# A change to a kernel

A Trainium2 kernel in raw Bass. Each change is traced through the code before it is run; then its result is given, and at the end why.

## The inputs

From the reference program:

~~~python
kernel_name = 'mk_gnn_preln_d1_gnn_r8_f63f50'
~~~

The reference program's inputs, by name, type and shape:

~~~text
x: float32 [12500, 64]
src: int32 [400000]
dst: int32 [400000]
edge_attr_3: float32 [400000, 3]
L0_gnn_W_node: float32 [3, 64, 64]
L0_gnn_W_e1: float32 [3, 3, 64]
L0_gnn_b_e1: float32 [3, 64]
L0_gnn_W_e2: float32 [3, 64, 64]
L0_gnn_b_e2: float32 [3, 64]
L0_gnn_Wa1: float32 [3, 131, 64]
L0_gnn_ba1: float32 [3, 64]
L0_gnn_Wa2: float32 [3, 64, 1]
L0_gnn_ba2: float32 [3, 1]
L0_gnn_bias: float32 [3, 64]
L0_gnn_ln_g: float32 [3, 64]
L0_gnn_ln_b: float32 [3, 64]
~~~

## The kernel

This version passes the check below. Parts that the changes do not touch are left out, as marked.

~~~python
from contextlib import ExitStack
import numpy as np
import concourse.bass as bass
from concourse import mybir
F32 = mybir.dt.float32
BF16 = mybir.dt.bfloat16
I32 = mybir.dt.int32
I16 = mybir.dt.int16
ALU = mybir.AluOpType
ACT = mybir.ActivationFunctionType
AX = mybir.AxisListType
P = 128
TILES = 5
EDGES = P * TILES
WIN = 32
WIN_BITS = 5
PARTS = 3
PICK = PARTS * WIN
TERMS = 6
SLOTS = 4
AHEAD = SLOTS - 1
GB = 7
LB = 2
# ... lines 24 to 28 left out
NUMBERS = 6
PREP = 12
BEYOND_STEPS = 9
def gnn_kernel(nc, x, src_t, dst_t, dst, eattr_t, w_node, w_node_t, w_e1, b_e1, w_e2, b_e2,
               wa1, ba1, wa2, ba2, bias, ln_g, ln_b, ident, ones, window_row, part_mask, ones_bf, first_node, out):
    N, C = x.shape
    L = w_node.shape[0]
    E = dst.shape[0]
    S = E // EDGES
    ROUNDS = S // SLOTS
    T = E // P
    BLOCKS = -(-N // P)
    GROUPS = BLOCKS // GB
    LGROUPS = BLOCKS // LB
    ROWS = LB * P
    LATEST = latest(S, N)
    LOOPED = len(looped(S, N))
    NPAD = BLOCKS * P
    FULL = N // P
    REST = N - FULL * P
# ... lines 49 to 51 left out
    SP_ROWS = S // 5
# ... lines 53 to 55 left out
    A = eattr_t.shape[0]
    MSG = TILES * 3 * C
    ATTR = TERMS * A
    K = PICK + ATTR + PARTS
    BOTTOM = slice(PICK, P)
    SPLIT = 625 if (A * E // P) % 625 == 0 else A * E // P // 15
    SPLITS = A * E // P // SPLIT
    assert SPLITS * SPLIT * P == A * E and 6 * SPLIT <= SLOTS * MSG and K <= P and PICK % 32 == 0
    ctx = ExitStack()
    with ctx:
        sb = lambda name, shape, dt=F32: ctx.enter_context(nc.sbuf_tensor(name, shape, dt))
        ps = lambda name, shape: ctx.enter_context(nc.psum_tensor(name, shape, F32))
        sem = lambda name: ctx.enter_context(nc.semaphore(name))
        dram = lambda name, shape, dt=F32: nc.dram_tensor(name, shape, dt, kind="Internal").ap()
        table = dram("gather_table", [2 * NPAD, 2 * C])
        ptable = dram("p_table", [L * NPAD, PARTS, C], BF16)
        attr_d = dram("attr_parts", [PARTS, A * E], BF16)
        rel_d = dram("dst_minus_base", [S, EDGES], I16)
        number_d = dram("supertile_numbers", [NUMBERS, S])
        acc = sb("acc", [P, max(NPAD, 8200 + T)])
        h = sb("h", [P, BLOCKS, C])
        src_all = sb("src_all", [P, T + AHEAD * TILES], I32)
# ... lines 78 to 84 left out
        idn = sb("idn", [P, P])
        iota_w = sb("iota_w", [P, WIN])
        pidx = sb("pidx", [P, 1])
        eps_c = sb("eps_c", [P, 1])
        wn = sb("wn", [C + 1, L, 3 * C])
        wnt = sb("wnt", [C, L, C])
        wab = sb("wab", [C, L, 2 * C])
        mask = sb("mask", [P, PARTS])
        wraw = sb("wraw", [P, L, 2 * C])
# ... lines 94 to 97 left out
        wo = sb("wo", [P, L, C])
        every = sb("every", [P, L, 4 * C + 3])
        ba2_all = sb("ba2_all", [P, L])
        cur = sb("cur", [P, 4 * C + 3])
        idx = sb("idx", [P, SLOTS, TILES], I32)
        msg_all = sb("msg_all", [P, SLOTS * TILES * 3 * C])
# ... lines 104 to 108 left out
        ain = msg_all[:, 0:2 * SPLIT].rearrange("p (u n) -> p u n", u=2)
# ... lines 110 to 119 left out
        hs = sb("hs", [P, 2, GB, C])
        hT = sb("hT", [C + 1, 2, GB * P])
        tabs = sb("tabs", [P, 2, GB, 3 * C])
        plow = sb("plow", [P, GB, C])
        pparts = sb("pparts", [P, 2, GB, PARTS, C], BF16)
        accs = sb("accs", [P, 2, ROWS])
        o1 = sb("o1", [P, GB, C])
        o2 = sb("o2", [P, GB, C])
        st = sb("st", [P, 4, GB])
        p1 = sb("p1", [P, 2, LB, C])
        p2 = sb("p2", [P, 2, LB, C])
        pst = sb("pst", [P, 2, 4, LB])
        zeros = sb("zeros", [P, ROWS])
        xg = sb("xg", [P, 2, LB, C])
        zr_ps = ps("zr_ps", [P, 4, 512])
# ... lines 135 to 140 stand in the diff
        s_base_w = sem("base_written")
        s_base_r = sem("base_read")
        s_prep = sem("dst_tables_ready")
# ... lines 144 to 150 stand in the diff
        s_zero = sem("acc_zeroed")
        s_hs = sem("h_staged")
        s_tr = sem("h_transposed")
        s_ht = sem("hT_ready")
        s_tab = sem("table_product_ready")
        s_tabs = sem("table_staged")
        s_pp = sem("p_split_step")
        s_ai = [sem(f"attributes_landed{u}") for u in range(2)]
        s_as_ = sem("attribute_split_step")
        s_ao = [sem(f"attribute_parts_written{u}") for u in range(2)]
        s_we = sem("edge_weights_step")
        s_wer = sem("edge_weights_laid_out")
        s_tw = [sem(f"table_written{u}") for u in range(2)]
        s_idx = sem("indices_laid_out")
        s_mark = sem("waits_passed")
        s_gat = [sem(f"gathered{k}") for k in range(SLOTS)]
        s_ld = [sem(f"edge_loads_landed{k}") for k in range(SLOTS)]
# ... lines 168 to 180 left out
        s_bs = sem("beyond_step")
        s_bi = sem("beyond_vector_step")
        s_as = sem("acc_staged")
        s_clear = sem("acc_group_cleared")
        s_up = sem("update_product_ready")
        s_ua = sem("update_step_a")
        s_var = sem("variance_ready")
        s_root = sem("root_ready")
        s_ub = sem("update_step_b")
# ... lines 190 to 193 left out
        s_lt = sem("new_tables_step")
        s_lw = [sem(f"new_tables_written{u}") for u in range(2)]
        s_xg = [sem(f"x_group_landed{u}") for u in range(2)]
        s_o = sem("output_group_ready")
        s_out = [sem(f"output_written{u}") for u in range(2)]
        s_blank = sem("odd_layers_table_blank")
        s_cur = sem(
"layer_constants_ready")
# ... lines 202 to 208 stand in the diff
            return l * S + s + (START + 1)
        def freed(l, s, ring):
            return l * S + s + (START + 1 - ring)
        def uses(l, i, k):
            return l * (ROUNDS + (k == 0)) + i
        def mark(eng):
            eng.sem_inc(s_mark, 1)
        def supertiles(eng, stages, nodes=()):
            last = S - 1 + max((lag for lag, _ in stages), default=0)
            def rounds(i, first):
                for k in range(SLOTS):
                    for lag, body in stages:
                        body(i + (k - lag) // SLOTS, i * SLOTS + (k - lag), (k - lag) % SLOTS)
# ... lines 222 to 230 left out
            per = STRIDE // SLOTS
            plain = min(LATEST * per, ROUNDS) if nodes else ROUNDS
            with eng.Fori(1, plain) as i:
                rounds(i, None)
            if nodes and LOOPED:
                with eng.Fori(LATEST, LATEST + LOOPED) as g:
                    for r in range(per):
                        rounds(g * per + r, (g, r))
            for n in range(ROUNDS * SLOTS, last + 1):
                for lag, body in stages:
                    if n - lag < S:
                        body((n - lag) // SLOTS, n - lag, (n - lag) % SLOTS)
            turns = sorted((STRIDE * (e // 2 * 2) + at + e % 2, e, order) for e in range(len(AFTER))
# ... lines 244 to 249 stand in the diff
            return l * LGROUPS + q + (1 - u)
        def composite(l):
            return upd_ps[0:C, l // 2, (l % 2) * 2 * C:(l % 2 + 1) * 2 * C]
        def update_bank(u):
            return (upd_ps, out_ps)[u][:, 0, :]
        def transpose_bank(u):
            return (upd_ps, out_ps)[u][0:C, 1, 0:ROWS]
        def acc_group(q):
            return acc[:, bass.ds(q * ROWS, ROWS)]
        def h_group(q):
            return h[:, bass.ds(q * LB, LB), :]
        def beyond(eng, l, body):
            mark(eng)
# ... lines 263 to 275 left out
        def tab_view():
            return zr_ps[:, :, :].rearrange("p b (u f) -> p (b u) f", u=2)
# ... lines 278 to 281 left out
        def dst_flat(): return acc[0:SP_ROWS, 0:5 * EDGES].bitcast(I32)
        def st_rel(): return acc[0:SP_ROWS, 3200:3200 + 5 * EDGES // 2].bitcast(I16)
        def number(r): return acc[0:SP_ROWS, 4800:4800 + NUMBERS * 5].rearrange("p (r n) -> p r n", n=5)[:, r, :]
        def numbers(): return acc[0:SP_ROWS, 4800:4800 + NUMBERS * 5].rearrange("p (r n) -> p r n", n=5)
        def st_base(): return acc[0:SP_ROWS, 4840:4845]
        def st_top(): return acc[0:SP_ROWS, 4845:4850]
        def st_first(): return acc[0:SP_ROWS, 4850:4855]
        def st_next(): return acc[0:SP_ROWS, 4855:4860]
        def off_all(): return acc[:, 5000:5000 + S]
        def number_row(r): return acc[0:1, 5640 + (r - 2) * S:5640 + (r - 1) * S]
        def dst_cols(): return acc[:, 8200:8200 + T].bitcast(I32)
        wa2_c, bias_c, g_c, b_c = (cur[:, n * C:(n + 1) * C] for n in range(4))
# ... lines 294 to 347 stand in the diff
                    sp.dma_start(ain[:, 1 - u, :], flat_in[:, bass.ds(c * SPLIT + SPLIT, SPLIT)]).then_inc(s_ai[1 - u], 16)
# ... lines 349 to 370 stand in the diff
                for u in range(2):
                    sp.wait_ge(s_lw[u], l * TURNS[u] * 32 + 16)
                sp.wait_ge(s_acc, done(l, -1))
                mark(sp)
                attr_rows = attr_d.rearrange("t (a e) -> (t a) e", a=A)
                def loads(s, k, p_row, landed):
                    sp.dma_start(rel[k][:, :], rel_d[bass.ds(s, 1), :].to_broadcast([PICK, EDGES])).then_inc(landed, 16)
                    sp.dma_start(right[0:PICK, k, 0:C], ptable[bass.ds(p_row, WIN)].rearrange("n t c -> (n t) c")).then_inc(landed, 16)
                    at = PICK
                    for parts in range(PARTS, 0, -1):
                        sp.dma_start(left[k][at:at + parts * A, :],
                                     attr_rows[0:parts * A, bass.ds(s * EDGES, EDGES)]).then_inc(landed, 16)
                        at += parts * A
                def window(s, v, c):
                    node = sp.value_load(start_i[0:1, bass.ds(s, 1)], min_val=0, max_val=N + WIN)
                    sp.wait_ge(s_bs, c * BEYOND_STEPS + 1)
                    row_ = nc.s_assert_within(node + v * WIN + l * NPAD, 0, L * NPAD - WIN)
# ... lines 388 to 391 left out
                def step(i, s, k):
                    base = sp.value_load(base_i[0:1, bass.ds(s, 1)], min_val=0, max_val=N - 1)
                    sp.wait_ge(s_zr, freed(l, s, SLOTS))
# ... lines 395 to 399 left out
        def _(pool):
            pool.memset(wraw[:, :, :], 0.0)
            pool.memset(wn[:, :, :], 0.0)
            pool.memset(h[:, FULL, :], 0.0).then_inc(s_const, 1)
            pool.memset(src_all[:, T:], 0)
# ... lines 405 to 407 left out
            pool.memset(eps_c[:, :], EPS)
            for l in range(L):
                pool.memset(every[:, l, 4 * C + 1:4 * C + 2], 0.0 if l < L - 1 else -3.0e38)
                pool.memset(every[:, l, 4 * C + 2:4 * C + 3], float(l % 2 * NPAD))
            pool.iota(iota_w[:, :], pattern=[[1, WIN]], base=0, channel_multiplier=0,
                      allow_small_or_imprecise_dtypes=True).then_inc(s_const, 1)
            for u in range(2):
# ... lines 415 to 421 stand in the diff
                pool.tensor_tensor(low, whole, out_parts(0), ALU.subtract).then_inc(chain, 1)
                pool.wait_ge(chain, n + 2)
                mark(pool)
                pool.tensor_copy(out_parts(1), low).then_inc(chain, 1)
                pool.wait_ge(chain, n + 3)
                pool.tensor_tensor(out_parts(2), low, out_parts(1), ALU.subtract).then_inc(chain, 1)
            def split_chunk(c, i, u):
                pool.wait_ge(s_ai[u], 16 * i + 16)
                pool.wait_ge(s_ao[u], 16 * i + 16)
                pool.wait_ge(s_as_, 4 * c + 1)
                mark(pool)
                split(lambda t: apart[:, u, t, :], ain[:, u, :], alow[:, :], s_as_, 4 * c + 1)
            with pool.Fori(0, SPLITS // 2) as c2:
                for u in range(2):
                    split_chunk(c2 * 2 + u, c2, u)
            split_chunk(SPLITS - 1, SPLITS // 2, 0)
# ... lines 438 to 451 stand in the diff
            with pool.Fori(0, L) as l:
                for u in range(2):
                    pool.wait_ge(s_lw[u], l * TURNS[u] * 32 + 16)
                mark(pool)
                def gather(k, landed):
                    for j in range(TILES):
                        pool.indirect_dma_start(
                            out=msg[k][:, j, 0:2 * C], out_offset=None, in_=table,
                            in_offset=bass.IndirectOffsetOnAxis(ap=idx[:, k, j:j + 1], axis=0)).then_inc(landed, 16)
                def window(s, v, c):
                    pool.wait_ge(s_bs, c * BEYOND_STEPS + 2)
                    mark(pool)
# ... lines 464 to 466 left out
                def step(i, s, k):
                    pool.wait_ge(s_idx, l * COPIES + s + 1)
                    pool.wait_ge(s_sc, freed(l, s, SLOTS))
                    mark(pool)
                    gather(k, s_gat[k])
# ... lines 472 to 495 stand in the diff
                def index_rows(k, s):
                    return act.activation(idx[:, k, :], src_all[:, bass.ds(s * TILES, TILES)], ACT.Identity,
                                          bias=row_c)
                def window(s, v, c):
                    act.wait_ge(s_bs, c * BEYOND_STEPS + 1)
                    index_rows(0, s).then_inc(s_bs, 1)
                    act.wait_ge(s_bs, c * BEYOND_STEPS + 4)
                    act.activation(msg[0][:, :, 2 * C:3 * C], r_part(0), ACT.Relu).then_inc(s_bs, 1)
                    act.wait_ge(s_bs, c * BEYOND_STEPS + 6)
                    act.activation(a[:, 0, :], logit[:, 0, :], ACT.Sigmoid, bias=ba2_c).then_inc(s_bs, 1)
                beyond(act, l, window)
                act.wait_ge(s_bi, l + 1)
                def lay_out(i, s, k):
                    act.wait_ge(s_zsum, freed(l, s, SLOTS))
# ... lines 510 to 512 left out
                def take_r(i, s, k):
                    act.wait_ge(s_zr, done(l, s))
                    act.wait_ge(s_sc, freed(l, s, SLOTS))
                    act.activation(msg[k][:, :, 2 * C:3 * C], r_part(k % 2), ACT.Relu).then_inc(s_r, 1)
                def attention(i, s, k):
                    act.wait_ge(s_log, done(l, s))
                    act.wait_ge(s_ahot, freed(l, s, 2))
                    act.activation(a[:, k % 2, :], logit[:, k % 2, :], ACT.Sigmoid, bias=ba2_c).then_inc(s_a, 1)
# ... lines 521 to 523 left out
                def stage_acc(q, u, v, s):
                    act.wait_ge(s_acc, done(l, s))
                    act.wait_ge(s_up, group_freed(l, q, u))
                    act.copy(accs[:, u, :], acc_group(q)).then_inc(s_as, 1)
# ... lines 528 to 545 left out
                def take_hT(q, u, v, s):
                    with act.If(l < L - 1):
                        act.wait_ge(s_ltr, group_done(l, q))
                        act.wait_ge(s_ltp, group_freed(l, q, u))
                        act.copy(hT[0:C, u, 0:ROWS], transpose_bank(u)).then_inc(s_lht, 1)
                    act.nop()
                def store(q, u, v, s):
                    with act.If(l < L - 1):
                        rows = lambda t, row: t[bass.ds(row, ROWS)].rearrange("(b p) f -> p b f", p=P)
                        act.wait_ge(s_lt, (l * LGROUPS + q + 1) * TSTEPS + 1)
                        act.dma_start(rows(table, ((l + 1) & 1) * NPAD + q * ROWS), tabs[:, u, 0:LB, 0:2 * C]).then_inc(s_lw[u], 16)
                        act.dma_start(rows(ptable.rearrange("n t c -> n (t c)"),
                                           nc.s_assert_within(l * NPAD + (q * ROWS + NPAD), 0, L * NPAD - ROWS)),
                                      pparts[:, u, 0:LB, :, :].rearrange("p b t c -> p b (t c)")).then_inc(s_lw[u], 16)
                    act.nop()
                    with act.If(l > L - 2):
                        act.wait_ge(s_o, q + 2)
                        if isinstance(q, int) and q == LGROUPS - 1:
                            act.dma_start(out[FULL * P - P:FULL * P, :], tabs[:, u, 0, 0:C]).then_inc(s_out[u], 16)
                            act.dma_start(out[FULL * P:N, :], tabs[0:REST, u, 1, 0:C]).then_inc(s_out[u], 16)
                        else:
                            act.dma_start(out[bass.ds(q * ROWS, ROWS)].rearrange("(b p) c -> p b c", p=P),
                                          tabs[:, u, 0:LB, 0:C]).then_inc(s_out[u], 16)
# ... lines 569 to 572 left out
        def _(pe):
            pe.sem_inc(s_zr, START)
            pe.sem_inc(s_sc, START)
            pe.wait_ge(s_in, IN_DMAS * 16)
            for s_ in (s_up, s_ltr, s_ltp):
                pe.sem_inc(s_, 1)
            pe.wait_ge(s_w, W_DMAS)
            for l in range(L):
                t = pe.matmul(composite(l),
                              wnt[:, l, :], wab[:, l, :], start=True, stop=True)
# ... lines 583 to 602 stand in the diff
                pe.wait_ge(s_wer, l + 1)
                def zr_product(par, k):
                    for j in range(TILES):
                        t = pe.matmul(zr_tile(par, j), left[k][0:K, j * P:(j + 1) * P], right[0:K, k, :],
                                      start=True, stop=True)
                    return t
                def message_sum(par, k):
                    for j in range(TILES):
                        t = pe.matmul(out_ps[:, par, 0:WIN], msg[k][:, j, C:3 * C], ahot[:, par, j, :],
                                      start=(j == 0), stop=(j == TILES - 1))
                    return t
                def window(s, v, c):
                    pe.wait_ge(s_bs, c * BEYOND_STEPS + 3)
                    zr_product(0, 0).then_inc(s_bs, 1)
                    pe.wait_ge(s_bs, c * BEYOND_STEPS + 8)
                    message_sum(0, 0).then_inc(s_bs, 1)
# ... lines 619 to 637 left out
                def table_product(q, u, v, s):
                    with pe.If(l < L - 1):
                        pe.wait_ge(s_lhs, group_done(l, q))
                        mark(pe)
                        for j in range(LB):
                            t = pe.transpose(transpose_bank(u)[:, j * P:(j + 1) * P], hs[:, u, j, :], idn[:, :])
                        t.then_inc(s_ltr, 1)
                        pe.wait_ge(s_lht, group_done(l, q))
                        for j in range(LB):
                            at = LB * C + j * 3 * C
                            t = pe.matmul(update_bank(u)[:, at:at + 3 * C], hT[:, u, j * P:(j + 1) * P],
                                          wn[:, bass.ds(l, 1), :], start=True, stop=True)
                        t.then_inc(s_ltp, 1)
                    pe.nop()
                supertiles(pe, [(0, products), (2, sums)], [(3, update_product), (9, table_product)])
# ... lines 653 to 659 stand in the diff
            dve.tensor_tensor(number(4), st_top(), st_base(), ALU.subtract).then_inc(s_fl, 1)
            dve.tensor_tensor(number(5), st_base(), st_first(), ALU.is_lt).then_inc(s_fl, 1)
            dve.tensor_tensor(number(2), st_base(), st_first(), ALU.max).then_inc(s_fl, 1)
            dve.tensor_scalar(st_next(), st_base(), float(WIN), None, ALU.add).then_inc(s_fl, 1)
            dve.wait_ge(s_fl, 6)
            dve.scalar_tensor_tensor(number(0), number(5), -float(LATE), st_base(), ALU.mult, ALU.add).then_inc(s_fl, 1)
            dve.scalar_tensor_tensor(number(3), number(5), -float(WIN), st_next(), ALU.mult, ALU.add).then_inc(s_fl, 1)
            dve.tensor_scalar(number(1), number(5), float(LATE - WIN), float(WIN), ALU.mult, ALU.add).then_inc(s_fl, 1)
# ... lines 668 to 673 stand in the diff
            dve.tensor_tensor(low(wlow), low(wraw), low(wpart)[:, 0], ALU.subtract).then_inc(s_we, 1)
            dve.wait_ge(s_we, 2)
            dve.tensor_copy(low(wpart)[:, 1], low(wlow)).then_inc(s_we, 1)
            dve.wait_ge(s_we, 3)
            dve.tensor_tensor(low(wpart)[:, 2], low(wlow), low(wpart)[:, 1], ALU.subtract).then_inc(s_we, 1)
            dve.tensor_scalar(low(wsel)[:, 0], low(wpart)[:, 0], mask[BOTTOM, 0:1], None, ALU.mult).then_inc(s_we, 1)
            dve.wait_ge(s_we, 5)
            dve.scalar_tensor_tensor(low(wsel)[:, 1], low(wpart)[:, 1], mask[BOTTOM, 1:2], low(wsel)[:, 0],
                                     ALU.mult, ALU.add).then_inc(s_we, 1)
            dve.wait_ge(s_we, 6)
            dve.scalar_tensor_tensor(low(wrow), low(wpart)[:, 2], mask[BOTTOM, 2:3], low(wsel)[:, 1],
                                     ALU.mult, ALU.add).then_inc(s_we, 1)
            dve.wait_ge(s_we, 7)
            dve.tensor_copy(wo[0:C, :, :], idn[0:C, 0:C].unsqueeze(1).to_broadcast([C, L, C])).then_inc(s_prep, 1)
            dve.wait_ge(s_base_r, 48)
            dve.tensor_tensor(rel_all[:, :].rearrange("p (s j) -> p s j", j=TILES),
                              dst_cols().rearrange("p (s j) -> p s j", j=TILES),
                              off_all().unsqueeze(2).to_broadcast([P, S, TILES]), ALU.subtract).then_inc(s_prep, 1)
# ... lines 692 to 697 left out
            dve.tensor_copy(number_row(4), first_i[0:1, :]).then_inc(s_prep, 1)
            dve.wait_ge(s_prep, 7)
            dve.tensor_tensor(number_row(2), number_row(4), number_row(5), ALU.add).then_inc(s_prep, 1)
            dve.wait_ge(s_prep, 8)
            dve.tensor_copy(more_i[0:1, :], number_row(2)).then_inc(s_prep, 1)
            dve.tensor_tensor_scan(number_row(3), number_row(2), number_row(2), 0.0, ALU.add, ALU.bypass).then_inc(s_prep, 1)
# ... lines 704 to 710 stand in the diff
                dve.wait_ge(chain, n + 1)
                dve.scalar_tensor_tensor(mid, stats[:, 0, :].unsqueeze(2).to_broadcast([P, width, C]), -1.0 / C,
                                         raw, ALU.mult, ALU.add).then_inc(chain, 1)
                dve.wait_ge(chain, n + 2)
# ... lines 715 to 734 stand in the diff
                dve.sem_inc(s_lw[u], 16)
                dve.sem_inc(s_out[u], 16)
            dve.wait_ge(s_comp, 1)
            dve.tensor_copy(every[:, :, 4 * C:4 * C + 1], ba2_all[:, :].unsqueeze(2))
            for l in range(L):
                at = (l - 1) % L
# ... lines 741 to 752 stand in the diff
            with dve.Fori(0, L) as l:
                dve.wait_ge(s_ub, l * LGROUPS * BSTEPS + 1)
                dve.wait_ge(s_clear, l * LGROUPS + 1)
                dve.wait_ge(s_acc, done(l, -1))
                dve.tensor_copy(cur[:, :], every[:, bass.ds(l, 1), :]).then_inc(s_cur, 1)
                dve.tensor_copy(right[BOTTOM, :, :], wrow[BOTTOM, bass.ds(l, 1), :].to_broadcast([P - PICK, SLOTS, 2 * C])).then_inc(s_wer, 1)
                dve.wait_ge(s_cur, l + 1)
                def window(s, v, c):
                    node = dve.value_load(start_i[0:1, bass.ds(s, 1)], min_val=0, max_val=N + WIN)
                    at = c * BEYOND_STEPS + 1
                    dve.wait_ge(s_bs, at + 1)
# ... lines 764 to 775 left out
                    dve.tensor_tensor(hot[:, 0, :, :], iota_w[:, :].unsqueeze(1).to_broadcast([P, TILES, WIN]),
                                      drel[:, :].unsqueeze(2).to_broadcast([P, TILES, WIN]), ALU.is_equal).then_inc(s_bs, 1)
                    dve.wait_ge(s_bs, at + 4)
# ... lines 779 to 784 left out
                    dve.tensor_reduce(logit[:, 0, :], zw[:, :, :], axis=AX.X, op=ALU.add).then_inc(s_bs, 1)
# ... lines 786 to 824 left out
                def add(i, s, k):
# ... lines 826 to 829 left out
                    dve.tensor_tensor(win, win, out_ps[:, k % 2, 0:WIN], ALU.add).then_inc(s_acc, 1)
                gain = lambda t: t.unsqueeze(1).to_broadcast([P, LB, C])
                def centre(q, u, v, s):
                    dve.wait_ge(s_as, group_done(l, q))
                    dve.tensor_copy(acc_group(q), zeros[:, :]).then_inc(s_clear, 1)
                    dve.wait_ge(s_up, group_done(l, q))
                    dve.wait_ge(s_ub, (l * LGROUPS + q - u) * BSTEPS + 1)
                    n = (l * LGROUPS + q) * ASTEPS + 1
                    dve.wait_ge(s_ua, n)
                    dve.tensor_tensor(p1[:, u, :, :], update_bank(u)[:, 0:LB * C].rearrange("p (b c) -> p b c", c=C),
                                      gain(bias_c), ALU.add).then_inc(s_ua, 1)
                    dve.wait_ge(s_ua, n + 1)
                    squares(p1[:, u, :, :], p1[:, u, :, :], p2[:, u, :, :], pst[:, u, :, :], LB, s_ua, n + 1).then_inc(s_var, 1)
                def new_h(q, u, v, s):
                    n = (l * LGROUPS + q) * BSTEPS + 1
                    dve.wait_ge(s_root, group_done(l, q))
                    dve.reciprocal(pst[:, u, 3, :], pst[:, u, 2, :]).then_inc(s_ub, 1)
                    dve.wait_ge(s_ub, n + 1)
                    dve.tensor_tensor(p1[:, u, :, :], p2[:, u, :, :], pst[:, u, 3, :].unsqueeze(2).to_broadcast([P, LB, C]),
                                      ALU.mult).then_inc(s_ub, 1)
                    dve.wait_ge(s_ub, n + 2)
                    dve.tensor_tensor(p2[:, u, :, :], p1[:, u, :, :], gain(g_c), ALU.mult).then_inc(s_ub, 1)
                    dve.wait_ge(s_ub, n + 3)
                    dve.tensor_tensor(p1[:, u, :, :], p2[:, u, :, :], gain(b_c), ALU.add).then_inc(s_ub, 1)
                    dve.wait_ge(s_ub, n + 4)
                    dve.scalar_tensor_tensor(h_group(q), p1[:, u, :, :], floor_c, h_group(q), ALU.max, ALU.add).then_inc(s_ub, 1)
                def results(q, u, v, s):
                    with dve.If(l < L - 1):
                        n = (l * LGROUPS + q) * TSTEPS + 1
# ... lines 859 to 876 stand in the diff
                        dve.wait_ge(s_lw[u], (L - 1) * TURNS[u] * 32 + 16)
                        dve.wait_ge(s_out[u], v * 16 + 16)
                        dve.wait_ge(s_xg[u], v * 16 + (32 if isinstance(q, int) and q == LGROUPS - 1 else 16))
                        dve.tensor_tensor(tabs[:, u, 0:LB, 0:C], h_group(q), xg[:, u, :, :], ALU.add).then_inc(s_o, 1)
                    dve.nop()
                supertiles(dve, [(0, window_pick), (1, z_sum), (1, edge_hot), (1, z_weighted), (2, hot_times_a),
                                 (1, logits), (3, add)], [(4, centre), (6, new_h), (10, results)])
def latest(supertiles, nodes):
    behind = 1
    while any(supertiles * (q + 1) * LB * P / nodes + SLACK > STRIDE * (q + behind)
# ... lines 887 to 893 left out
def first_node(supertiles, nodes):
# ... lines 895 to 898 left out
def part_mask(attrs):
    part = [j for j in range(PARTS) for _ in range((PARTS - j) * attrs)] + list(range(PARTS))
# ... lines 901 to 903 left out
def laid_out(inputs):
    keep = np.ascontiguousarray
    src, dst = np.asarray(inputs["src"]), np.asarray(inputs["dst"])
# ... lines 907 to 934 left out
~~~

## The check

Each version is built for the chip and then run in the instruction-level simulator with its race detector on. The run must end, and the outputs must be finite and agree with the reference within bounds. A version can fail by a data race, a semaphore race, a deadlock, NaN or inf, wrong values, a read of memory that it has not written, or a refusal by the build. The simulator fills memory that was never written with NaN and refuses most reads of bytes that still belong to an earlier tile.

## Change 1, to the kernel above

~~~diff
--- before.py
+++ after.py
@@ -135,6 +135,7 @@
         out_ps = ps("out_ps", [P, 2, 512])
         upd_ps = ps("upd_ps", [P, 2, 512])
         s_in = sem("inputs_landed")
+        s_dst = sem("flat_dst_landed")
         s_x = sem("x_landed")
         s_const = sem("constants_made")
         s_fl = sem("flat_dst_step")
@@ -144,7 +145,6 @@
         s_ln0 = sem("first_ln_step")
         s_ln0v = sem("first_variance_ready")
         s_ln0r = sem("first_root_ready")
-        s_h = sem("h_ready")
         s_w = sem("weights_landed")
         s_comp = sem("composite_product_ready")
         s_wn = sem("composite_weights_ready")
@@ -202,7 +202,7 @@
         block = ctx.enter_context(nc.Block())
         W_DMAS = 16 * (9 + 3 * L)
         LOADS = 16 * (2 + PARTS)
-        IN_DMAS = 7 + SLOTS + 2 + 2 * TERMS + PARTS
+        IN_DMAS = 5 + SLOTS + 2 + 2 * TERMS + PARTS
         ASTEPS, BSTEPS, TSTEPS = 4, 5, 5
         LSTEPS = 5
         def done(l, s):
@@ -244,6 +244,23 @@
                            for order, (at, _) in enumerate(nodes))
             for _, e, order in turns:
                 nodes[order][1](AFTER[e], e % 2, e // 2 + (LOOPED if e % 2 == 0 else 0), S - 1)
+        def first_groups(eng, *stages):
+            last = GROUPS - 1 + max(lag for lag, _ in stages)
+            peel = -(-max(lag for lag, _ in stages) // 2) * 2
+            for n in range(peel):
+                for lag, body in stages:
+                    if n >= lag:
+                        body(n - lag, (n - lag) // 2, (n - lag) % 2)
+            with eng.Fori(peel // 2, GROUPS // 2) as q2:
+                for u in range(2):
+                    for lag, body in stages:
+                        body(q2 * 2 + (u - lag), q2 + (u - lag) // 2, (u - lag) % 2)
+            for n in range(GROUPS, last + 1):
+                for lag, body in stages:
+                    if n - lag < GROUPS:
+                        body(n - lag, (n - lag) // 2, (n - lag) % 2)
+        def first_transpose_bank(u):
+            return (upd_ps, out_ps)[u]
         def group_done(l, q):
             return l * LGROUPS + q + 2
         def group_freed(l, q, u):
@@ -294,54 +311,20 @@
         ba2_c, floor_c, row_c = (cur[:, 4 * C + n:4 * C + n + 1] for n in range(3))
         @block.sync
         def _(sp):
-            sp.dma_start(src_all[:, 0:T], src_t).then_inc(s_in, 16)
+            flat_in = eattr_t.rearrange("a e -> (a e)").rearrange("(p n) -> p n", p=P)
+            flat_out = attr_d.rearrange("t (p n) -> p t n", p=P)
+            sp.dma_start(dst_flat(), dst.rearrange("(p n) -> p n", p=SP_ROWS)).then_inc(s_dst, 16)
+            sp.dma_start(st_first(), first_node.rearrange("(p n) -> p n", p=SP_ROWS)).then_inc(s_dst, 16)
+            sp.dma_start(ain[:, 0, :], flat_in[:, 0:SPLIT]).then_inc(s_ai[0], 16)
+            sp.wait_ge(s_const, 1)
+            sp.dma_start(h[:, 0:FULL, :], x[0:FULL * P, :].rearrange("(b p) c -> p b c", p=P)).then_inc(s_x, 16)
+            sp.dma_start(h[0:REST, FULL, :], x[FULL * P:N, :]).then_inc(s_x, 16)
             sp.dma_start(dst_cols(), dst_t).then_inc(s_in, 16)
-            sp.dma_start(st_first(), first_node.rearrange("(p n) -> p n", p=SP_ROWS)).then_inc(s_in, 16)
-            sp.dma_start(acc[0:SP_ROWS, 0:5 * EDGES].bitcast(I32), dst.rearrange("(p n) -> p n", p=SP_ROWS)).then_inc(s_in, 16)
-            sp.dma_start(idn[:, :], ident).then_inc(s_in, 16)
-            sp.dma_start(hT[C:C + 1, 0, :], ones[0:1, 0:GB * P]).then_inc(s_in, 16)
-            sp.dma_start(hT[C:C + 1, 1, :], ones[0:1, 0:GB * P]).then_inc(s_in, 16)
             for k in range(SLOTS):
                 sp.dma_start(left[k][PICK + ATTR:K, :], ones_bf[0:PARTS, :]).then_inc(s_in, 16)
             sp.dma_start(pidx[:, :], window_row).then_inc(s_in, 16)
-            sp.dma_start(mask[:, :], part_mask).then_inc(s_in, 16)
-            sp.wait_ge(s_const, 1)
-            for t in range(TERMS):
-                rows = slice(PICK + t * A, PICK + (t + 1) * A)
-                sp.dma_start(wraw[rows, :, 0:C], wa1[:, 2 * C:2 * C + A, :].rearrange("l a c -> a l c")).then_inc(s_in, 16)
-                sp.dma_start(wraw[rows, :, C:2 * C], w_e1.rearrange("l a c -> a l c")).then_inc(s_in, 16)
-            for t in range(PARTS):
-                row_ = PICK + ATTR + t
-                sp.dma_start(wraw[row_:row_ + 1, :, C:2 * C], b_e1.rearrange("(o l) c -> o l c", o=1)).then_inc(s_in, 16)
-            sp.dma_start(h[:, 0:FULL, :], x[0:FULL * P, :].rearrange("(b p) c -> p b c", p=P)).then_inc(s_x, 16)
-            sp.dma_start(h[0:REST, FULL, :], x[FULL * P:N, :]).then_inc(s_x, 16)
-            sp.wait_ge(s_fl, 10)
-            sp.dma_start(number_d.rearrange("r (p n) -> p r n", p=SP_ROWS), numbers()).then_inc(s_base_w, 16)
-            sp.dma_start(rel_d.rearrange("(p a) n -> p (a n)", p=SP_ROWS), st_rel()).then_inc(s_base_w, 16)
-            sp.wait_ge(s_base_w, 32)
-            sp.dma_start(off_all(), number_d[0].partition_broadcast(P)).then_inc(s_base_r, 16)
-            sp.dma_start(start_off[:, :], number_d[1].partition_broadcast(P)).then_inc(s_base_r, 16)
-            sp.dma_start(acc[0:1, 5640:5640 + (NUMBERS - 2) * S], number_d[2:NUMBERS].rearrange("r n -> (r n)").unsqueeze(0)).then_inc(s_base_r, 16)
-            for dst_ap, src_ap in [
-                    (wnt[:, :, :], w_node_t.rearrange("l a b -> a l b")),
-                    (wab[:, :, C:2 * C], wa1[:, 0:C].rearrange("l a b -> a l b")),
-                    (wab[:, :, 0:C], wa1[:, C:2 * C].rearrange("l a b -> a l b")),
-                    (wo[C:2 * C, :, :], w_e2.rearrange("l a b -> a l b")),
-                    (every[:, :, 0:C], wa2.rearrange("l c a -> a l c").to_broadcast([P, L, C])),
-                    (every[:, :, C:2 * C], bias.unsqueeze(0).to_broadcast([P, L, C])),
-                    (every[:, :, 2 * C:3 * C], ln_g.unsqueeze(0).to_broadcast([P, L, C])),
-                    (every[:, :, 3 * C:4 * C], ln_b.unsqueeze(0).to_broadcast([P, L, C])),
-                    (ba2_all[:, :], ba2.rearrange("l a -> a l").to_broadcast([P, L]))]:
-                sp.dma_start(dst_ap, src_ap).then_inc(s_w, 16)
-            for l in range(L):
-                at = (l - 1) % L
-                sp.dma_start(wn[0:C, at, C:2 * C], w_node[l]).then_inc(s_w, 16)
-                sp.dma_start(wn[C:C + 1, at, 0:C], ba1[l:l + 1]).then_inc(s_w, 16)
-                sp.dma_start(wn[C:C + 1, at, C:2 * C], b_e2[l:l + 1]).then_inc(s_w, 16)
-            flat_in = eattr_t.rearrange("a e -> (a e)").rearrange("(p n) -> p n", p=P)
-            flat_out = attr_d.rearrange("t (p n) -> p t n", p=P)
+            sp.dma_start(src_all[:, 0:T], src_t).then_inc(s_in, 16)
             def split_io(c, u, last):
-                cols = lambda t, c_: t[..., bass.ds(c_ * SPLIT, SPLIT)]
                 if not last:
                     sp.wait_ge(s_as_, 4 * c + 1)
                     mark(sp)
@@ -349,22 +332,12 @@
                 sp.wait_ge(s_as_, 4 * c + 5)
                 mark(sp)
                 sp.dma_start(flat_out[:, :, bass.ds(c * SPLIT, SPLIT)], apart[:, u, :, :]).then_inc(s_ao[u], 16)
-            sp.dma_start(ain[:, 0, :], flat_in[:, 0:SPLIT]).then_inc(s_ai[0], 16)
             with sp.Fori(0, SPLITS // 2) as c2:
                 for u in range(2):
                     split_io(c2 * 2 + u, u, False)
             split_io(SPLITS - 1, 0, True)
             for u in range(2):
                 sp.wait_ge(s_ao[u], 16 * ((SPLITS + 1 - u) // 2) + 16)
-            with sp.Fori(0, GROUPS // 2) as q2:
-                for u in range(2):
-                    q = q2 * 2 + u
-                    sp.wait_ge(s_tabs, q + 2)
-                    rows = lambda t: t[bass.ds(q * (GB * P), GB * P)].rearrange("(b p) f -> p b f", p=P)
-                    sp.dma_start(rows(table), tabs[:, u, :, 0:2 * C]).then_inc(s_tw[u], 16)
-                    sp.wait_ge(s_pp, q * 4 + 5)
-                    sp.dma_start(rows(ptable.rearrange("n t c -> n (t c)")),
-                                 pparts[:, u, :, :, :].rearrange("p b t c -> p b (t c)")).then_inc(s_tw[u], 16)
             for u in range(2):
                 sp.wait_ge(s_tw[u], GROUPS * 16 + 32)
             with sp.Fori(0, L) as l:
@@ -415,7 +388,6 @@
                 pool.sem_inc(s_ao[u], 16)
                 pool.sem_inc(s_tw[u], 32)
             pool.sem_inc(s_as_, 1)
-            pool.sem_inc(s_pp, 1)
             def split(out_parts, whole, low, chain, n):
                 pool.tensor_copy(out_parts(0), whole).then_inc(chain, 1)
                 pool.wait_ge(chain, n + 1)
@@ -438,14 +410,6 @@
             pool.wait_ge(s_prep, PREP)
             mark(pool)
             pool.memset(acc[:, :], 0.0).then_inc(s_zero, 1)
-            with pool.Fori(0, GROUPS // 2) as q2:
-                for u in range(2):
-                    q = q2 * 2 + u
-                    pool.wait_ge(s_tabs, q + 2)
-                    pool.wait_ge(s_tw[u], q2 * 32 + 32)
-                    pool.wait_ge(s_pp, q * 4 + 1)
-                    mark(pool)
-                    split(lambda t: pparts[:, u, :, t, :], tabs[:, u, :, 2 * C:3 * C], plow[:, :, :], s_pp, q * 4 + 1)
             pool.wait_ge(s_blank, 16)
             for u in range(2):
                 pool.wait_ge(s_tw[u], GROUPS * 16 + 32)
@@ -472,24 +436,70 @@
                 supertiles(pool, [(0, step)])
         @block.scalar
         def _(act):
+            act.dma_start(mask[:, :], part_mask).then_inc(s_in, 16)
+            act.dma_start(idn[:, :], ident).then_inc(s_in, 16)
+            act.dma_start(hT[C:C + 1, 0, :], ones[0:1, 0:GB * P]).then_inc(s_in, 16)
+            act.dma_start(hT[C:C + 1, 1, :], ones[0:1, 0:GB * P]).then_inc(s_in, 16)
+            act.wait_ge(s_const, 1)
+            for t in range(TERMS):
+                rows = slice(PICK + t * A, PICK + (t + 1) * A)
+                act.dma_start(wraw[rows, :, 0:C], wa1[:, 2 * C:2 * C + A, :].rearrange("l a c -> a l c")).then_inc(s_in, 16)
+                act.dma_start(wraw[rows, :, C:2 * C], w_e1.rearrange("l a c -> a l c")).then_inc(s_in, 16)
+            for t in range(PARTS):
+                row_ = PICK + ATTR + t
+                act.dma_start(wraw[row_:row_ + 1, :, C:2 * C], b_e1.rearrange("(o l) c -> o l c", o=1)).then_inc(s_in, 16)
+            act.wait_ge(s_fl, 10)
+            act.dma_start(number_d.rearrange("r (p n) -> p r n", p=SP_ROWS), numbers()).then_inc(s_base_w, 16)
+            act.dma_start(rel_d.rearrange("(p a) n -> p (a n)", p=SP_ROWS), st_rel()).then_inc(s_base_w, 16)
+            for dst_ap, src_ap in [
+                    (wnt[:, :, :], w_node_t.rearrange("l a b -> a l b")),
+                    (wab[:, :, C:2 * C], wa1[:, 0:C].rearrange("l a b -> a l b")),
+                    (wab[:, :, 0:C], wa1[:, C:2 * C].rearrange("l a b -> a l b")),
+                    (wo[C:2 * C, :, :], w_e2.rearrange("l a b -> a l b")),
+                    (every[:, :, 0:C], wa2.rearrange("l c a -> a l c").to_broadcast([P, L, C])),
+                    (every[:, :, C:2 * C], bias.unsqueeze(0).to_broadcast([P, L, C])),
+                    (every[:, :, 2 * C:3 * C], ln_g.unsqueeze(0).to_broadcast([P, L, C])),
+                    (every[:, :, 3 * C:4 * C], ln_b.unsqueeze(0).to_broadcast([P, L, C])),
+                    (ba2_all[:, :], ba2.rearrange("l a -> a l").to_broadcast([P, L]))]:
+                act.dma_start(dst_ap, src_ap).then_inc(s_w, 16)
+            for l in range(L):
+                at = (l - 1) % L
+                act.dma_start(wn[0:C, at, C:2 * C], w_node[l]).then_inc(s_w, 16)
+                act.dma_start(wn[C:C + 1, at, 0:C], ba1[l:l + 1]).then_inc(s_w, 16)
+                act.dma_start(wn[C:C + 1, at, C:2 * C], b_e2[l:l + 1]).then_inc(s_w, 16)
+            act.wait_ge(s_base_w, 32)
+            act.dma_start(off_all(), number_d[0].partition_broadcast(P)).then_inc(s_base_r, 16)
+            act.dma_start(start_off[:, :], number_d[1].partition_broadcast(P)).then_inc(s_base_r, 16)
+            act.dma_start(acc[0:1, 5640:5640 + (NUMBERS - 2) * S], number_d[2:NUMBERS].rearrange("r n -> (r n)").unsqueeze(0)).then_inc(s_base_r, 16)
             act.wait_ge(s_const, 2)
             act.dma_start(table[NPAD:2 * NPAD].rearrange("(b p) f -> p b f", p=P),
                           zeros[:, 0:2 * C].unsqueeze(1).to_broadcast([P, BLOCKS, 2 * C])).then_inc(s_blank, 16)
-            with act.Fori(0, GROUPS) as q:
-                act.wait_ge(s_ln0v, q + 1)
-                act.activation(st[:, 2, :], st[:, 1, :], ACT.Sqrt, bias=eps_c[:, :], scale=1.0 / C).then_inc(s_ln0r, 1)
+            act.sem_inc(s_tabs, 1)
             act.sem_inc(s_r, START)
             act.sem_inc(s_a, START)
             for s_ in (s_as, s_root, s_lhs, s_lht):
                 act.sem_inc(s_, 1)
-            act.wait_ge(s_h, 1)
-            with act.Fori(0, GROUPS // 2) as q2:
-                for u in range(2):
-                    q = q2 * 2 + u
-                    act.copy(hs[:, u, :, :], h[:, bass.ds(q * GB, GB), :]).then_inc(s_hs, 1)
-                    act.wait_ge(s_tr, q + 1)
-                    act.copy(hT[0:C, u, 0:512], out_ps[0:C, 0, :])
-                    act.copy(hT[0:C, u, 512:GB * P], out_ps[0:C, 1, 0:GB * P - 512]).then_inc(s_ht, 1)
+            def first_hT(q, i, u):
+                act.wait_ge(s_tr, q + 1)
+                act.copy(hT[0:C, u, 0:512], first_transpose_bank(u)[0:C, 0, :])
+                act.copy(hT[0:C, u, 512:GB * P], first_transpose_bank(u)[0:C, 1, 0:GB * P - 512]).then_inc(s_ht, 1)
+            def first_root(q, i, u):
+                act.wait_ge(s_ln0v, q + 1)
+                act.activation(st[:, 2, :], st[:, 1, :], ACT.Sqrt, bias=eps_c[:, :], scale=1.0 / C).then_inc(s_ln0r, 1)
+            def first_stage(q, i, u):
+                act.wait_ge(s_ln0, (q + 1) * LSTEPS + 1)
+                act.copy(hs[:, u, :, :], h[:, bass.ds(q * GB, GB), :]).then_inc(s_hs, 1)
+            def first_rows(q, i, u):
+                act.wait_ge(s_tab, q + 1)
+                act.wait_ge(s_tw[u], i * 32 + 32)
+                act.copy(tabs[:, u, :, :], tab_view()[:, 0:GB, 0:3 * C]).then_inc(s_tabs, 1)
+            def first_store(q, i, u):
+                rows = lambda t: t[bass.ds(q * (GB * P), GB * P)].rearrange("(b p) f -> p b f", p=P)
+                act.wait_ge(s_pp, q * 4 + 5)
+                act.dma_start(rows(table), tabs[:, u, :, 0:2 * C]).then_inc(s_tw[u], 16)
+                act.dma_start(rows(ptable.rearrange("n t c -> n (t c)")),
+                              pparts[:, u, :, :, :].rearrange("p b t c -> p b (t c)")).then_inc(s_tw[u], 16)
+            first_groups(act, (1, first_hT), (0, first_root), (0, first_stage), (3, first_store), (2, first_rows))
             with act.Fori(0, L) as l:
                 act.wait_ge(s_acc, done(l, -1))
                 act.wait_ge(s_cur, l + 1)
@@ -583,20 +593,20 @@
             t.then_inc(s_comp, 1)
             pe.wait_ge(s_wn, 1)
             mark(pe)
-            with pe.Fori(0, GROUPS // 2) as q2:
-                for u in range(2):
-                    q = q2 * 2 + u
-                    pe.wait_ge(s_hs, q + 1)
-                    mark(pe)
-                    for j in range(GB):
-                        t = pe.transpose(out_ps[0:C, j // 4, (j % 4) * P:(j % 4 + 1) * P], hs[:, u, j, :], idn[:, :])
-                    t.then_inc(s_tr, 1)
-                    pe.wait_ge(s_ht, q + 1)
-                    pe.wait_ge(s_tabs, q + 1)
-                    for j in range(GB):
-                        t = pe.matmul(tab_view()[:, j, 0:3 * C], hT[:, u, j * P:(j + 1) * P], wn[:, L - 1, :],
-                                      start=True, stop=True)
-                    t.then_inc(s_tab, 1)
+            def first_transposes(q, i, u):
+                pe.wait_ge(s_hs, q + 1)
+                mark(pe)
+                for j in range(GB):
+                    t = pe.transpose(first_transpose_bank(u)[0:C, j // 4, (j % 4) * P:(j % 4 + 1) * P], hs[:, u, j, :], idn[:, :])
+                t.then_inc(s_tr, 1)
+            def first_product(q, i, u):
+                pe.wait_ge(s_ht, q + 1)
+                pe.wait_ge(s_tabs, q + 1)
+                for j in range(GB):
+                    t = pe.matmul(tab_view()[:, j, 0:3 * C], hT[:, u, j * P:(j + 1) * P], wn[:, L - 1, :],
+                                  start=True, stop=True)
+                t.then_inc(s_tab, 1)
+            first_groups(pe, (0, first_transposes), (1, first_product))
             pe.wait_ge(s_tabs, GROUPS + 1)
             with pe.Fori(0, L) as l:
                 pe.wait_ge(s_acc, done(l, -1))
@@ -653,7 +663,7 @@
         @block.vector
         def _(dve):
             f3 = dst_flat().rearrange("p (a n) -> p a n", n=EDGES)
-            dve.wait_ge(s_in, IN_DMAS * 16)
+            dve.wait_ge(s_dst, 32)
             dve.tensor_reduce(st_base(), f3, axis=AX.X, op=ALU.min).then_inc(s_fl, 1)
             dve.tensor_reduce(st_top(), f3, axis=AX.X, op=ALU.max).then_inc(s_fl, 1)
             dve.wait_ge(s_fl, 2)
@@ -668,6 +678,7 @@
             dve.wait_ge(s_fl, 9)
             dve.tensor_tensor(st_rel().rearrange("p (a n) -> p a n", n=EDGES), f3,
                               number(0).unsqueeze(2).to_broadcast([SP_ROWS, 5, EDGES]), ALU.subtract).then_inc(s_fl, 1)
+            dve.wait_ge(s_in, IN_DMAS * 16)
             low = lambda t: t[BOTTOM]
             dve.tensor_copy(low(wpart)[:, 0], low(wraw)).then_inc(s_we, 1)
             dve.wait_ge(s_we, 1)
@@ -704,7 +715,6 @@
             dve.wait_ge(s_prep, 10)
             dve.tensor_copy(total_i[0:1, :], number_row(3)[:, S - 1:S]).then_inc(s_prep, 1)
             dve.tensor_tensor(first_i[0:1, :], number_row(3), number_row(2), ALU.subtract).then_inc(s_prep, 1)
-            dve.wait_ge(s_x, 32)
             dve.wait_ge(s_const, 2)
             def squares(raw, sq, mid, stats, width, chain, n):
                 dve.tensor_reduce(stats[:, 0, :], raw, axis=AX.X, op=ALU.add).then_inc(chain, 1)
@@ -715,20 +725,8 @@
                 dve.tensor_tensor(sq, mid, mid, ALU.mult).then_inc(chain, 1)
                 dve.wait_ge(chain, n + 3)
                 return dve.tensor_reduce(stats[:, 1, :], sq, axis=AX.X, op=ALU.add)
-            for s_ in (s_ln0, s_tabs, s_bs, s_ua, s_ub, s_lt, s_clear, s_o):
+            for s_ in (s_ln0, s_pp, s_bs, s_ua, s_ub, s_lt, s_clear, s_o):
                 dve.sem_inc(s_, 1)
-            with dve.Fori(0, GROUPS) as q:
-                n = q * LSTEPS + 1
-                dve.wait_ge(s_ln0, n)
-                squares(h[:, bass.ds(q * GB, GB), :], o1[:, :, :], o2[:, :, :], st, GB, s_ln0, n).then_inc(s_ln0v, 1)
-                dve.wait_ge(s_ln0r, q + 1)
-                dve.reciprocal(st[:, 3, :], st[:, 2, :]).then_inc(s_ln0, 1)
-                dve.wait_ge(s_ln0, n + 4)
-                dve.scalar_tensor_tensor(h[:, bass.ds(q * GB, GB), :], o2[:, :, :], 0.0,
-                                         st[:, 3, :].unsqueeze(2).to_broadcast([P, GB, C]),
-                                         ALU.max, ALU.mult).then_inc(s_ln0, 1)
-            dve.wait_ge(s_ln0, GROUPS * LSTEPS + 1)
-            dve.sem_inc(s_h, 1)
             for s_ in (s_pick, s_zsum, s_zw, s_log, s_hot, s_ahot, s_acc):
                 dve.sem_inc(s_, START)
             for u in range(2):
@@ -741,12 +739,33 @@
                 dve.tensor_copy(wn[0:C, at, 0:C], composite(l)[:, 0:C])
                 dve.tensor_copy(wn[0:C, at, 2 * C:3 * C], composite(l)[:, C:2 * C])
             dve.drain().then_inc(s_wn, 1)
-            with dve.Fori(0, GROUPS // 2) as q2:
-                for u in range(2):
-                    q = q2 * 2 + u
-                    dve.wait_ge(s_tab, q + 1)
-                    dve.wait_ge(s_tw[u], q2 * 32 + 32)
-                    dve.tensor_copy(tabs[:, u, :, :], tab_view()[:, 0:GB, 0:3 * C]).then_inc(s_tabs, 1)
+            def first_centre(q, i, u):
+                n = q * LSTEPS + 1
+                dve.wait_ge(s_ln0, n)
+                squares(h[:, bass.ds(q * GB, GB), :], o1[:, :, :], o2[:, :, :], st, GB, s_ln0, n).then_inc(s_ln0v, 1)
+            def first_h(q, i, u):
+                n = q * LSTEPS + 1
+                dve.wait_ge(s_ln0r, q + 1)
+                dve.reciprocal(st[:, 3, :], st[:, 2, :]).then_inc(s_ln0, 1)
+                dve.wait_ge(s_ln0, n + 4)
+                dve.scalar_tensor_tensor(h[:, bass.ds(q * GB, GB), :], o2[:, :, :], 0.0,
+                                         st[:, 3, :].unsqueeze(2).to_broadcast([P, GB, C]),
+                                         ALU.max, ALU.mult).then_inc(s_ln0, 1)
+            def p_parts(part, whole, low, chain, n):
+                dve.wait_ge(chain, n)
+                dve.tensor_copy(part(0), whole).then_inc(chain, 1)
+                dve.wait_ge(chain, n + 1)
+                dve.tensor_tensor(low, whole, part(0), ALU.subtract).then_inc(chain, 1)
+                dve.wait_ge(chain, n + 2)
+                dve.tensor_copy(part(1), low).then_inc(chain, 1)
+                dve.wait_ge(chain, n + 3)
+                dve.tensor_tensor(part(2), low, part(1), ALU.subtract).then_inc(chain, 1)
+            def first_parts(q, i, u):
+                dve.wait_ge(s_tabs, q + 2)
+                p_parts(lambda t: pparts[:, u, :, t, :], tabs[:, u, :, 2 * C:3 * C], plow[:, :, :], s_pp, q * 4 + 1)
+            dve.wait_ge(s_x, 32)
+            first_groups(dve, (0, first_centre), (3, first_parts), (0, first_h))
+            dve.wait_ge(s_ln0, GROUPS * LSTEPS + 1)
             for u in range(2):
                 dve.wait_ge(s_tw[u], GROUPS * 16 + 32)
             dve.wait_ge(s_zero, 1)
@@ -859,18 +878,10 @@
                         dve.wait_ge(s_ltp, group_done(l, q))
                         dve.wait_ge(s_lw[u], (l * TURNS[u] + v) * 32 + 16)
                         dve.wait_ge(s_lt, n)
-                        part = lambda t: pparts[:, u, 0:LB, t, :]
                         dve.tensor_copy(tabs[:, u, 0:LB, :],
                                         update_bank(u)[:, LB * C:LB * 4 * C].rearrange("p (b f) -> p b f", b=LB)).then_inc(s_lt, 1)
-                        dve.wait_ge(s_lt, n + 1)
-                        whole = tabs[:, u, 0:LB, 2 * C:3 * C]
-                        dve.tensor_copy(part(0), whole).then_inc(s_lt, 1)
-                        dve.wait_ge(s_lt, n + 2)
-                        dve.tensor_tensor(plow[:, 0:LB, :], whole, part(0), ALU.subtract).then_inc(s_lt, 1)
-                        dve.wait_ge(s_lt, n + 3)
-                        dve.tensor_copy(part(1), plow[:, 0:LB, :]).then_inc(s_lt, 1)
-                        dve.wait_ge(s_lt, n + 4)
-                        dve.tensor_tensor(part(2), plow[:, 0:LB, :], part(1), ALU.subtract).then_inc(s_lt, 1)
+                        p_parts(lambda t: pparts[:, u, 0:LB, t, :], tabs[:, u, 0:LB, 2 * C:3 * C], plow[:, 0:LB, :],
+                                s_lt, n + 1)
                     dve.nop()
                     with dve.If(l > L - 2):
                         dve.wait_ge(s_ub, (l * LGROUPS + q + 1) * BSTEPS + 1)
~~~

### Trace

1. The hunks in order.
 - `s_dst` is added and `s_h` dropped; `IN_DMAS` constant goes from 7 to 5.
 - `first_groups` and `first_transpose_bank` (banks of `upd_ps`/`out_ps`) are added.
 - sync: flat dst and `st_first` go on `s_dst`; `ain` chunk 0, `h`, `dst_cols`, `left` ones, `pidx` and `src_all` are reordered; the rest of the loads and the table stores leave this queue.
 - gpsimd: the `s_pp` seed and the P split leave.
 - scalar: takes mask, identity, weights, number tables and table stores, the `s_tabs` seed, and the stages hT, root, stage, store, rows.
 - tensor: `first_transposes`, `first_product`.
 - vector: waits `s_dst`, then `s_in` later; takes centre, parts, h; `p_parts` is reused in `results`.

2. `s_in` count. sync: `dst_cols`, SLOTS ones, `pidx`, `src_all`. scalar: mask, identity, two hT rows, 2*TERMS, PARTS. Outside the three named terms that is 7 = 5+2. The total matches. `s_dst` has two DMAs, 32. `s_w` still has 9+3L.

3. Do the startup waits form a cycle? scalar issues all its `s_in` DMAs before `wait_ge(s_fl, 10)`; vector reaches `s_fl` 10 on `s_dst` alone, before it waits `s_in`. The order is acyclic. `wraw` and `wn` are filled after `s_const` 1, and `eps_c` is read after `s_const` 2. `h` loads follow the memset that carries `s_const` 1.

4. `first_groups` indices. scalar and vector have max lag 3, peel 4; tensor has lag 1, peel 2. Loop trip q2=2, u=0, lag 3: q=1, i=2+(-3)//2=0, parity 1, as (4-3)//2=0 gives. The tail covers n from GROUPS to GROUPS+2. Each stage visits every group once if GROUPS is even, which the old `GROUPS // 2` loops and `GROUPS * 16 + 32` required too.

5. Deadlock at trip n? vector: centre(n), parts(n-3), h(n). scalar: hT(n-1), root(n), stage(n), store(n-3), rows(n-2). tensor: transposes(n), product(n-1). parts(n-3) needs rows(n-3), one trip earlier. stage(n) needs h(n), which needs root(n), already issued. transposes(n) needs `s_hs` n+1 from stage(n). product(n-1) needs `s_ht` n and `s_tabs` n: seed 1 plus rows 0..n-2 gives n. rows(n-2) needs product(n-2), one trip earlier. Last trips: store(GROUPS-1) at n=GROUPS+2 needs parts(GROUPS-1), issued in that same trip. All waits can be met.

6. `s_ln0`: from n, `squares` adds 3, reciprocal and final product add 2, giving n+5 = (q+1)*5+1, which stage waits. `s_pp`: seed 1, four per group, q*4+5 at the store. In `results`, one copy plus `p_parts(n + 1)` gives n+5, TSTEPS. The counts agree.

7. PSUM. transposes(0) writes `upd_ps`, where `composite` lay. Could vector still be reading it? `pe.wait_ge(s_wn, 1)` follows vector's `drain().then_inc(s_wn, 1)`, which the Trainium skill's PSUM page accepts as a completion point. For q=2, product(0) had waited `s_ht` 1, so bank set 0 has been read. `tab_view` is rewritten by product(q+1) only after `s_tabs` q+2. No bank is shared at one time.

8. Reuse of SBUF buffers. hT(q) overwrites half u: scalar had waited `s_tab` q-1 in rows(q-2), so product(q-2) is over. rows(q) waits `s_tw[u]` i*32+32, all DMAs of q-2; parts(q) no longer waits `s_tw` itself, but waits `s_tabs` q+2, which comes after that wait. So `pparts` is safe. `plow` is now vector's only, and each chain waits its previous step.

9. What went with the removed sync block? The old sync queue ran: `sp.wait_ge(s_ao[u], 16 * ((SPLITS + 1 - u) // 2) + 16)`, then issued the table DMAs that raise `s_tw[u]`. Thus anyone waiting on `s_tw[u]` at `GROUPS * 16 + 32` also knew that every attribute-part DMA out of `apart` had landed. Now scalar issues those DMAs, and scalar never waits on `s_ao` or on anything sync does after it.

10. Does that knowledge matter? `ain` is `msg_all[:, 0:2 * SPLIT]`. The definitions of `alow` and `apart` are left out, but `6 * SPLIT <= SLOTS * MSG` fits exactly: 2 for `ain`, 1 for `alow`, 3 for `apart` (two buffers of three BF16 parts). Nothing else visible makes six. So `apart` lies in `msg_all`, the bytes of `msg[k]`.

11. Does gpsimd itself wait for the last part DMAs? In `split_chunk` it waits `s_ao[u]` 16*i+16. Seed is 16. For the last chunk (u=0, i=SPLITS//2) this covers the earlier u=0 chunks only. For u=1 the last wait, i=SPLITS//2-1, covers all but the last u=1 DMA. Taking SPLITS=15 as an example: `s_ao[0]` ends at 144 and gpsimd waited 128; `s_ao[1]` ends at 128 and gpsimd waited 112. Only sync waits for 144 and 128.

12. Path from there to the first gather in layer 0, as far as printed: `s_prep`, memset of `acc`, `s_blank`, `s_tw[u]` (scalar DMAs), `s_lw[u]` 16 (vector seed), then `s_idx` and `s_sc` freed. `s_sc` passes for the first four slots on START. `s_idx` comes from scalar's `lay_out`, behind `s_acc`, `s_cur`, `s_bi`, `s_zsum` freed. The printed vector section before the layer loop waits `s_tw` and `s_zero`, neither from sync. If `beyond` runs windows, its gather waits `s_bs` +2, raised by scalar's `index_rows` after +1: again no sync step. A few lines of `lay_out` and `beyond` are left out; no printed line supplies the edge.

13. Is any other writer of `msg` covered? `take_r` waits `s_zr`, behind the matmuls that read what sync loads, and sync issues those after its `s_ao` waits. That writer appears ordered. The gathers into `msg[k][:, j, 0:2 * C]` are not: gpsimd DMAs write bytes from which sync's last two DMAs read. The Trainium skill's DMA page states that nothing orders DMAs across the 16 engines and that the completion semaphore is the ordering available.

14. In time, the part DMAs probably land well before the tables are done, so values would likely be right; but the ordering is missing on every schedule. Counts, banks and waits elsewhere hold. The forecast is a data race between the attribute-part DMAs reading `apart` and the first gathers into `msg_all`, with the left-out aliases and waits as the remaining doubt.

Verdict before the run: it fails with a data race (chance of passing: 27 in 100).

### Result

The version failed with a data race.

~~~text
RaceCondition: Single-core race (core 0)
WRITE(msg_all) without proper synchronization with prior op READ(msg_all) that updates attribute_parts_written0 to 144, but this WRITE only waited on attribute_parts_written0 >= 128. Both are SDMA packets (numbered per (queue, engine) ring, over the whole run, in the order their producers registered them): prior is packets on HWDGE queue of SP (qSPDynamicHW) engines 0,1,2,3,4,5,6,7,8,9,10,11,12,13,14,15 (#40 on engine 0); current is packets on SWDGE queue 0 (qPoolDynamic) engines 0,1,2,3,4,5,6,7,8,9,10,11,12,13,14,15 (#10 on engine 0): different DMA queues, and nothing but a waited semaphore o [cut]
Prior Instruction I-118 :  SP DMACopy out=[dt.bfloat16@attr_parts_set+8750:[[9375, 128], [1200000, 3], [1, 625]]] in=[dt.bfloat16@msg_all_set+3750:[[7680, 128], [625, 3], [1, 625]]] queue=qSPDynamicHW mode=Copy oob_is_err=True cce_op=AluOpType.bypass single_packet=False ant_dge_precooked=True  update:S[attribute_parts_written0]+=16
Current Instruction I-786 :  PL DMACopy out=[dt.float32@msg_all_set+1920:[[3840, 128], [1, 128]]] in=[dt.float32@gather_table_set:[[128, 25088], [1, 128]], dt.int32@idx_set+10:[[20, 128], [1, 1]], R[Pool_last_index_784]] queue=qPoolDynamic mode=Copy oob_is_err=True cce_op=AluOpType.bypass single_packet=False ant_dge_precooked=False  update:S[gathered2]+=16
~~~

## Trying a fix

Steps 9 to 12 already found this. I-118, sync's last `apart` DMA, raises `s_ao[0]` to 144. I-786, a gather by gpsimd, knew only 128, from `split_chunk`. Gpsimd must know both totals, 144 and 128 with `SPLITS` 15, before gathering. The message's ring sentence is cut.

~~~diff
--- before.py
+++ after.py
@@ -412,4 +412,6 @@
             pool.memset(acc[:, :], 0.0).then_inc(s_zero, 1)
             pool.wait_ge(s_blank, 16)
+            for u in range(2):
+                pool.wait_ge(s_ao[u], 16 * ((SPLITS + 1 - u) // 2) + 16)
             for u in range(2):
                 pool.wait_ge(s_tw[u], GROUPS * 16 + 32)
~~~

Every gather now follows both final `s_ao` totals. The DMA that raises `s_ao[0]` to 144 followed the last `s_as_` step, so gpsimd's own use of `alow` and `apart` is covered too. Sync's splitting needs nothing that gpsimd issues after this wait, so no cycle appears, and no count changes. `take_r` stays ordered through sync's loads. The remaining risk is a second race hidden by this one, for instance in the left-out aliases of `msg_all`. Chance of passing: 86 in 100.

The patched version passed the check.

The run confirms that the added waits close the race and that no second fault shows in this check; the patched version was not run on a chip. They cure the fault and keep all of change 1. Gpsimd gives up only freedom to start gathers before the part DMAs land. The 128 wait on `s_ao[1]` was not tested alone. The forecast's risk in left-out aliases did not show.

## Why change 1 failed

The deciding rule stands in both the message (only a waited semaphore orders different DMA queues) and the Trainium skill's DMA page (the completion semaphore is the ordering that a kernel has). Before the change, sync's wait ahead of the table stores carried that order through `s_tw[u]` to gpsimd.

A chip is exposed: a late read would send gathered rows into `attr_d`. Corruption on a chip was not run, and the long work in between makes it unlikely in time.

The trace in hindsight. Steps 9 to 12 decided it, and the message bears out their totals for `s_ao[0]`, 144 against 128.

Step 9 is false in "scalar never waits on `s_ao` or on anything sync does after it": `take_r` waits `s_zr`, behind matmuls on sync's later loads, as step 13 itself says.

Step 13 is too wide on the gathers. The read named by the message starts at fp32 column 1875. With 960 columns a slot, slot 0 ends at 960 and slot 1's last gather at 1856; slot 2, from 1920, is the first to overlap.

Step 10 inferred the aliases from left-out lines; the source offset 3750 settles that `apart` lies in `msg_all`. Step 12 left `lay_out` and `beyond` partly unseen; the failing run settles that they supply no edge for this pair. The last `s_ao[1]` DMA, which gpsimd had waited for only up to 112, is not named by the message; the patched version waits for it too.

To carry over. When DMAs move from one issuing queue to another, list every wait that stood before them on the old queue and check whether a reader of their semaphore relied on it, above all for scratch buffers whose bytes are reused later.
